# A change to a kernel

A Trainium2 kernel in raw Bass. Each change is traced through the code before it is run; then its result is given, and at the end why.

## The inputs

From the reference program:

~~~python
kernel_name = 'mk_adaln_ffn_d1_seqx_r8_8eb6b4'
_drawn_inputs = setup_inputs
def setup_inputs(seed: int=0):
    np.random.seed(seed)
    _w = jnp.asarray
    def _rec_inputs():
        import jax
        import jax.numpy as jnp
        _rk = jax.random.key(seed)
        x = -0.0003929 + 0.9999 * jax.random.normal(jax.random.fold_in(_rk, 1), (2, 512, 128), jnp.float32)
        _lenS = 512 - jax.random.randint(jax.random.fold_in(_rk, 7), (2,), 0, max(1, 512 // 4) + 1, jnp.int32)
        _lenS2 = 512 - jax.random.randint(jax.random.fold_in(_rk, 8), (2,), 0, max(1, 512 // 4) + 1, jnp.int32)
        cond_1024 = 0.00513981 + 1.0024 * jax.random.normal(jax.random.fold_in(_rk, 11), (2, 128), jnp.float32)
        return (x, cond_1024)
    x, cond_1024 = _rec_inputs()
    def _L0_cond_setup():
        import jax, jax.numpy as jnp
        import numpy as np
        key = jax.random.key(seed)
        k1, k2, k3, k4 = jax.random.split(key, 4)
        B, L, D = (32, 64, 128)
        scale = 1.0 / np.sqrt(D)
        return {'x': jax.random.normal(k1, (B, L, D), dtype=jnp.float32), 'h0': jax.random.normal(k2, (B, D), dtype=jnp.float32), 'Wx': jax.random.normal(k3, (D, D), dtype=jnp.float32) * scale, 'Wh': jax.random.normal(k4, (D, D), dtype=jnp.float32) * scale}
    _L0_cond_all = _L0_cond_setup()
    _L0_cond_in = {k: v for k, v in _L0_cond_all.items() if k in ('Wx', 'Wh')}
    del _L0_cond_all
    def _L0_ffn_setup():
        import jax, jax.numpy as jnp
        import numpy as np
        DIM = 128
        NUM_EXPERTS = 8
        EXPERT_DIM = 384
        B, S = (1, 256)
        key = jax.random.key(seed)
        ks = jax.random.split(key, 7)
        sd = 0.02
        x = jax.random.normal(ks[0], (B, S, DIM), dtype=jnp.float32)
        Wr = jax.random.normal(ks[1], (DIM, NUM_EXPERTS), dtype=jnp.float32) * sd
        br = jnp.zeros((NUM_EXPERTS,), dtype=jnp.float32)
        W1 = jax.random.normal(ks[2], (NUM_EXPERTS, DIM, EXPERT_DIM), dtype=jnp.float32) * sd
        b1 = jnp.zeros((NUM_EXPERTS, EXPERT_DIM), dtype=jnp.float32)
        W2 = jax.random.normal(ks[3], (NUM_EXPERTS, EXPERT_DIM, DIM), dtype=jnp.float32) * sd
        b2 = jnp.zeros((NUM_EXPERTS, DIM), dtype=jnp.float32)
        return {'x': x, 'Wr': Wr, 'br': br, 'W1': W1, 'b1': b1, 'W2': W2, 'b2': b2}
    _L0_ffn_all = _L0_ffn_setup()
    _L0_ffn_in = {k: v for k, v in _L0_ffn_all.items() if k in ('Wr', 'br', 'W1', 'b1', 'W2', 'b2')}
    del _L0_ffn_all
    return {'x': x, 'cond_1024': cond_1024, 'L0_cond_Wx': _L0_cond_in['Wx'], 'L0_cond_Wh': _L0_cond_in['Wh'], 'L0_ffn_Wr': _L0_ffn_in['Wr'], 'L0_ffn_br': _L0_ffn_in['br'], 'L0_ffn_W1': _L0_ffn_in['W1'], 'L0_ffn_b1': _L0_ffn_in['b1'], 'L0_ffn_W2': _L0_ffn_in['W2'], 'L0_ffn_b2': _L0_ffn_in['b2']}
def setup_inputs(seed=0):
    import zlib
    import numpy as np
    out = dict(_drawn_inputs(seed))
    spreads = {'L0_ffn_br': (0.0, 0.1), 'L0_ffn_b1': (0.0, 0.399), 'L0_ffn_b2': (0.0, 0.1)}
    factors = {'cond_1024': 8.0}
    for name, (base, spread) in spreads.items():
        noise = np.random.default_rng([zlib.crc32(name.encode()), seed]).standard_normal(out[name].shape)
        drawn = base * np.exp(spread * noise) if base else spread * noise
        out[name] = jnp.asarray(drawn.astype(out[name].dtype))
    for name, factor in factors.items():
        out[name] = (out[name] * factor).astype(out[name].dtype)
    return out
~~~

## The kernel

This version passes the check below. Lines that stand in the diff are not repeated here, as marked.

~~~python
import concourse.bass as bass
from concourse import mybir
from concourse.alu_op_type import AluOpType as ALU
# ... lines 4 to 17 stand in the diff
        def sb(name, shape, dt=F32):
            return ctx.enter_context(nc.sbuf_tensor(name, shape, dt))
        def ps(name, shape, dt=F32):
            return ctx.enter_context(nc.psum_tensor(name, shape, dt))
        def sem(name):
            return ctx.enter_context(nc.semaphore(name))
        x_sb = sb("x_sb", [N, NCH, D])
        cond_sb = sb("cond_sb", [B, D])
        Wx_sb = sb("Wx_sb", [D, D])
        Wh_sb = sb("Wh_sb", [D, D])
# ... lines 28 to 55 stand in the diff
        cond_loaded = sem("cond_loaded")
        wx_loaded = sem("wx_loaded")
        wh_loaded = sem("wh_loaded")
# ... lines 59 to 270 stand in the diff
def kernel(**inputs):
    import numpy as _np
    import concourse.bacc as _bacc
    from concourse import mybir as _mybir
    from concourse.bass_utils import run_bass_kernel_spmd as _run
    nc = _bacc.Bacc("TRN2", target_bir_lowering=False, num_devices=1)
    arrays, args = {}, []
    for name in _INS:
        a = _np.ascontiguousarray(inputs[name])
        arrays[f"in_{name}_dram"] = a
        args.append(nc.dram_tensor(f"in_{name}_dram", a.shape, _mybir.dt.from_np(a.dtype), kind="ExternalInput").ap())
    for i, (shape, dtype) in enumerate(_OUTS):
        dt = _mybir.dt.from_np(_np.dtype(dtype))
        args.append(nc.dram_tensor(f"out_{i}_dram", shape, dt, kind="ExternalOutput").ap())
    build(nc, *args)
    r = _run(nc, [arrays], core_ids=[0])
    got = tuple(r.results[0][f"out_{i}_dram"] for i in range(len(_OUTS)))
    return got[0]
~~~

## The check

Each version is built for the chip and then run in the instruction-level simulator with its race detector on. The run must end, and the outputs must be finite and agree with the reference within bounds. A version can fail by a data race, a semaphore race, a deadlock, NaN or inf, wrong values, a read of memory that it has not written, or a refusal by the build. The simulator fills memory that was never written with NaN and refuses most reads of bytes that still belong to an earlier tile. The race detector takes semaphore waits and drains, with what follows from them, as order. Queue order serves between TensorE's matmuls and transposes, except in the row-tile case below; on another engine it does not order a compute instruction's write after an earlier compute instruction's read, whatever the distance. It also counts as data races, when nothing orders them, two engines on one PSUM bank and 32-partition quadrant, reads included; two matmuls from different row tiles of one tiling mode into one bank and quadrant; and two Pool instructions in which different Q7 cores both read or both write the same 16 partitions, the cores being counted from each operand's start partition. A wait on an engine's compute instruction covers its earlier compute instructions. Most reads of SBUF or PSUM bytes last written under another tensor's name are refused, padding included.

## Change 1, to the kernel above

~~~diff
--- before.py
+++ after.py
@@ -4,14 +4,29 @@
 from contextlib import ExitStack
 F32 = mybir.dt.float32
 BF16 = mybir.dt.bfloat16
+F16 = mybir.dt.float16
 ACT = mybir.ActivationFunctionType
-AX = mybir.AxisListType
 B, T, D = 2, 512, 128
 E, H = 8, 384
 KB = H // 128
-C = 64
+C = 32
 N = B * C
 NCH = T // C
+UP = 2.0 ** 10
+S_MASK = 2
+S_HM = S_MASK + 2
+S_MM = S_HM + 2
+PER = 2
+MM1 = KB * E + KB
+MM2 = KB * E + 1
+S_GELU = [S_MM + ((k + 1) * (E + 1) - 1) // PER + 1 for k in range(KB)]
+S_TURN, S_STORE = 1, 2
+S_XT, S_XP = 3, 4
+S_XT0, S_XP0 = C - 6, C - 4
+S_W1 = 5
+assert S_W1 + 3 * E + 1 < C
+assert S_MM + (MM1 + MM2 - 1) // PER < C
+assert S_GELU[KB - 1] + 1 < S_MM + (MM1 + (KB - 1) * E) // PER
 def build(nc, x, cond, Wx, Wh, Wr, br, W1, b1, W2, b2, out):
     ctx = ExitStack()
     with ctx:
@@ -28,28 +43,56 @@
         Wr_sb = sb("Wr_sb", [D, E])
         br_sb = sb("br_sb", [N, E])
         W1_sb = sb("W1_sb", [D, E, H])
-        b1_sb = sb("b1_sb", [E, H])
         W2_sb = sb("W2_sb", [128, E, KB, D])
-        b2_sb = sb("b2_sb", [E, D])
+        b_sb = sb("b_sb", [128, H + D])
+        Wh_up = sb("Wh_up", [D, D])
+        Wh_rest = sb("Wh_rest", [D, D])
+        Wh_part = sb("Wh_part", [D, 3, D], BF16)
+        Wh_16 = sb("Wh_16", [D, D], F16)
+        Wr_up = sb("Wr_up", [D, E])
+        Wr_rest = sb("Wr_rest", [D, E])
+        Wr_part = sb("Wr_part", [D, 3, E], BF16)
+        Wr_16 = sb("Wr_16", [D, E], F16)
+        br_up = sb("br_up", [N, E])
+        W1_rest = sb("W1_rest", [D, E, H])
+        W1_part = sb("W1_part", [D, 3, E, H], BF16)
+        W1_16 = sb("W1_16", [D, E, H], F16)
+        W2_rest = sb("W2_rest", [128, E, KB, D])
+        W2_part = sb("W2_part", [128, 3, E, KB, D], BF16)
+        W2_16 = sb("W2_16", [128, E, KB, D], F16)
+        b_rest = sb("b_rest", [128, H + D])
+        b_part = sb("b_part", [128, H + D], BF16)
         ident = sb("ident", [128, 128])
         ident16 = sb("ident16", [128, 128], BF16)
         desc = sb("desc", [N, E])
-        xT = sb("xT", [D, NCH, N])
-        hT = sb("hT", [D, NCH + 1, B, C])
+        x_stage = sb("x_stage", [N, 2, D])
+        xT = sb("xT", [D, 2, N])
+        h0_up = sb("h0_up", [D, B])
+        hi = sb("hi", [D, 2, B, C], F16)
+        lo = sb("lo", [D, 2, B, C], F16)
+        extreme = sb("extreme", [128, 1 + KB])
         logit = sb("logit", [N, E])
-        top = sb("top", [N, 8])
+        top = sb("top", [N, 1])
         cand = sb("cand", [N, E])
         first = sb("first", [N, 1])
-        onehot = sb("onehot", [N, E], BF16)
-        onehotT = sb("onehotT", [E, N])
-        hm = sb("hm", [D, E, N])
+        onehot = sb("onehot", [128, 4, 32], BF16)
+        onehotT = sb("onehotT", [128, N], BF16)
+        mask_up = sb("mask_up", [128, E, N], F16)
+        mask_one = sb("mask_one", [128, E, N], F16)
+        hm_hi = sb("hm_hi", [D, E, N], F16)
+        hm_lo = sb("hm_lo", [D, E, N], F16)
         g = sb("g", [128, KB, N])
-        gm = sb("gm", [128, KB, E, N])
-        y_sb = sb("y_sb", [N, NCH, D])
+        g_hi = sb("g_hi", [128, KB, N], F16)
+        g_lo = sb("g_lo", [128, KB, N], F16)
+        gm_hi = sb("gm_hi", [128, KB, E, N], F16)
+        gm_lo = sb("gm_lo", [128, KB, E, N], F16)
+        yT = sb("yT", [D, N])
+        y_sb = sb("y_sb", [N, 2, D])
         pre = ps("pre", [128, 2, 512])
+        state = ps("state", [128, 256, B])
         mask = ps("mask", [128, E, N])
         z = ps("z", [128, 2, 512])
-        y = ps("y", [128, 512])
+        y = ps("y", [128, 4, 128])
         small = ps("small", [128, 4, 128])
         x0_loaded = sem("x0_loaded")
         x_loaded = sem("x_loaded")
@@ -59,212 +102,417 @@
         wr_loaded = sem("wr_loaded")
         w1_loaded = sem("w1_loaded")
         w2_loaded = sem("w2_loaded")
+        w2_first_loaded = sem("w2_first_loaded")
+        b_loaded = sem("b_loaded")
         ident_zeroed = sem("ident_zeroed")
         ident_ready = sem("ident_ready")
         ident16_ready = sem("ident16_ready")
         desc_ready = sem("desc_ready")
+        pads_zeroed = sem("pads_zeroed")
+        x_staged = sem("x_staged")
         xT_made = sem("xT_made")
         xT_ready = sem("xT_ready")
+        projected = sem("projected")
         h0_made = sem("h0_made")
         h0_ready = sem("h0_ready")
+        wh_up_ready = sem("wh_up_ready")
+        wh_split = sem("wh_split")
+        wh_16_ready = sem("wh_16_ready")
+        wr_split = sem("wr_split")
+        b_split = sem("b_split")
+        w1_cast = sem("w1_cast")
+        w1_rest = sem("w1_rest")
+        w2_split = sem("w2_split")
         summed = sem("summed")
         h_ready = sem("h_ready")
+        lo_ready = sem("lo_ready")
         logits_made = sem("logits_made")
         route_step = sem("route_step")
         onehot_ready = sem("onehot_ready")
         onehotT_made = sem("onehotT_made")
         onehotT_ready = sem("onehotT_ready")
         mask_made = sem("mask_made")
+        mask_up_ready = sem("mask_up_ready")
+        mask_one_ready = sem("mask_one_ready")
         hm_ready = sem("hm_ready")
         z_made = sem("z_made")
         g_ready = sem("g_ready")
+        g_lo_ready = sem("g_lo_ready")
         gm_ready = sem("gm_ready")
         y_made = sem("y_made")
+        yT_ready = sem("yT_ready")
+        y_turned = sem("y_turned")
         y_ready = sem("y_ready")
         stored = sem("stored")
         block = ctx.enter_context(nc.Block())
-        S_MASK = 5
-        S_MM1 = 9
-        S_MM2 = S_MM1 + KB * (E + 1) + 1
-        R = 5
-        def state(t):
-            k = t + C
-            return hT[:, k // C, :, k % C]
-        def pre_of(t):
-            return pre[:, t // C % 2, t % C:t % C + C + 1:C]
+        def columns(buf, q, s):
+            if buf is pre:
+                return pre[:, q, s:s + C + 1:C]
+            return buf[:, q, :, s]
+        def before(q, s):
+            return (q, s - 1) if s else (1 - q, C - 1)
         @block.sync
         def _(sp):
             for b in range(B):
                 sp.dma_start(x_sb[b * C:(b + 1) * C, 0, :], x[b, 0:C, :]).then_inc(x0_loaded, 16)
-            sp.dma_start(Wh_sb[:, :], Wh).then_inc(wh_loaded, 16)
+            sp.dma_start(W1_sb[:, :, :], W1.rearrange("e d h -> d e h")).then_inc(w1_loaded, 16)
             for b in range(B):
                 sp.dma_start(x_sb[b * C:(b + 1) * C, 1:NCH, :],
                              x[b, C:T, :].rearrange("(c s) d -> s c d", s=C)).then_inc(x_loaded, 16)
-            sp.dma_start(W1_sb[:, :, :], W1.rearrange("e d h -> d e h")).then_inc(w1_loaded, 16)
-            sp.dma_start(b1_sb[:, :], b1).then_inc(w1_loaded, 16)
             sp.dma_start(W2_sb[:, :, :, :].rearrange("p e k d -> p (e k) d"),
                          W2.rearrange("e (k p) d -> p (e k) d", p=128)).then_inc(w2_loaded, 16)
-            sp.dma_start(b2_sb[:, :], b2).then_inc(w2_loaded, 16)
-            for c in range(NCH):
+            def store(c, q):
                 sp.wait_ge(y_ready, c + 1)
                 for b in range(B):
                     sp.dma_start(out[b, c * C:(c + 1) * C, :],
-                                 y_sb[b * C:(b + 1) * C, c, :]).then_inc(stored, 16)
+                                 y_sb[b * C:(b + 1) * C, q, :]).then_inc(stored, 16)
+            for c in range(NCH):
+                store(c, c % 2)
             sp.wait_ge(stored, 16 * B * NCH)
         @block.gpsimd
         def _(pool):
+            def stage_x(c, q):
+                if c >= 2:
+                    pool.wait_ge(xT_made, c - 1)
+                nc.gpsimd.tensor_copy(x_stage[:, q, :], x_sb[:, c, :]).then_inc(x_staged, 1)
+            def split_w2(k):
+                w, rest = W2_sb[:, :, k, :], W2_rest[:, :, k, :]
+                nc.gpsimd.tensor_tensor(rest, w, W2_part[:, 0, :, k, :], ALU.subtract).then_inc(w2_split, 1)
+                nc.gpsimd.tensor_copy(W2_16[:, :, k, :], w).then_inc(w2_split, 1)
+                pool.wait_ge(w2_split, 4 * k + 1)
+                nc.gpsimd.tensor_copy(W2_part[:, 1, :, k, :], rest).then_inc(w2_split, 1)
+                pool.wait_ge(w2_split, 4 * k + 3)
+                nc.gpsimd.tensor_tensor(W2_part[:, 2, :, k, :], rest, W2_part[:, 1, :, k, :], ALU.subtract)\
+                  .then_inc(w2_split, 1)
             nc.gpsimd.memset(ident[:, :], 0.0).then_inc(ident_zeroed, 1)
+            nc.gpsimd.memset(b_sb[:, :], 0.0).then_inc(pads_zeroed, 1)
+            nc.gpsimd.memset(onehot[:, :, :], 0.0).then_inc(pads_zeroed, 1)
             pool.wait_ge(ident_zeroed, 1)
             nc.gpsimd.affine_select(out=ident[:, :], in_=ident[:, :], compare_op=ALU.not_equal, fill=1.0,
                                     base=0, pattern=[[-1, 128]], channel_multiplier=1).then_inc(ident_ready, 1)
+            pool.dma_start(Wr_sb[:, :], Wr).then_inc(wr_loaded, 16)
+            pool.dma_start(br_sb[:, :], br.rearrange("(o e) -> o e", o=1).to_broadcast([N, E])).then_inc(wr_loaded, 16)
+            pool.wait_ge(pads_zeroed, 2)
+            for i in range(3):
+                pool.dma_start(b_sb[32 * i:32 * i + E, 0:H], b1).then_inc(b_loaded, 16)
+                pool.dma_start(b_sb[32 * i:32 * i + E, H:H + D], b2).then_inc(b_loaded, 16)
+            pool.dma_start(W2_part[:, 0, :, :, :].rearrange("p e k d -> p (e k) d"),
+                           W2.rearrange("e (k p) d -> p (e k) d", p=128)).then_inc(w2_first_loaded, 16)
             for e in range(E):
                 last = nc.gpsimd.memset(desc[:, e:e + 1], float(E - e))
             last.then_inc(desc_ready, 1)
-        def hidden_gelu(act, c, k):
-            act.wait_ge(z_made, KB * c + k + 1)
-            nc.scalar.activation(g[:, k, :], z[:, k % 2, 0:N], ACT.Gelu).then_inc(g_ready, 1)
+            pool.wait_ge(x_loaded, 16 * B)
+            stage_x(1, 1)
+            pool.wait_ge(w2_loaded, 16)
+            pool.wait_ge(w2_first_loaded, 16)
+            split_w2(0)
+            stage_x(2, 0)
+            split_w2(1)
+            stage_x(3, 1)
+            split_w2(2)
+            for c in range(4, NCH):
+                stage_x(c, c % 2)
         @block.scalar
         def _(act):
+            def step(t, q, s):
+                act.wait_ge(summed, t + 1)
+                nc.scalar.activation(columns(hi, q, s), columns(pre, q, s), ACT.Tanh, scale=1 / UP)
+                nc.scalar.activation(state[:, 0, :], columns(pre, q, s), ACT.Tanh, scale=1 / UP).then_inc(h_ready, 1)
+            def ffn_slot(c, s):
+                if s == 0 and c > 0:
+                    take_y(c - 1)
+                if s == S_MASK + 1:
+                    act.wait_ge(mask_made, c + 1)
+                    nc.scalar.mul(mask_up[:, :, :], mask[:, :, :], UP).then_inc(mask_up_ready, 1)
+                for k in range(KB):
+                    if s == S_GELU[k]:
+                        act.wait_ge(z_made, KB * c + k + 1)
+                        nc.scalar.activation(g_hi[:, k, :], z[:, k % 2, 0:N], ACT.Gelu, scale=1 / UP)
+                        nc.scalar.activation(g[:, k, :], z[:, k % 2, 0:N], ACT.Gelu, scale=1 / UP)\
+                          .then_inc(g_ready, 1)
+            def take_y(c):
+                act.wait_ge(y_made, c + 1)
+                nc.scalar.mul(yT[:, :], y[:, 0, 0:N], 1 / UP).then_inc(yT_ready, 1)
+            def cast_w1(e, i):
+                if i == 0:
+                    nc.scalar.copy(W1_part[:, 0, e, :], W1_sb[:, e, :]).then_inc(w1_cast, 1)
+                elif i == 1:
+                    nc.scalar.copy(W1_16[:, e, :], W1_sb[:, e, :]).then_inc(w1_cast, 1)
+                else:
+                    act.wait_ge(w1_rest, 2 * e + 1)
+                    nc.scalar.copy(W1_part[:, 1, e, :], W1_rest[:, e, :]).then_inc(w1_cast, 1)
             act.dma_start(Wx_sb[:, :], Wx).then_inc(wx_loaded, 16)
+            act.dma_start(Wh_sb[:, :], Wh).then_inc(wh_loaded, 16)
             act.dma_start(cond_sb[:, :], cond).then_inc(cond_loaded, 16)
-            act.dma_start(Wr_sb[:, :], Wr).then_inc(wr_loaded, 16)
-            act.dma_start(br_sb[:, :], br.rearrange("(o e) -> o e", o=1).to_broadcast([N, E])).then_inc(wr_loaded, 16)
-            for t in range(T):
-                c, s = divmod(t, C)
-                act.wait_ge(summed, t + 1)
-                nc.scalar.activation(state(t), pre_of(t), ACT.Tanh).then_inc(h_ready, 1)
-                if c >= 1:
-                    k, r = divmod(s - 2 - S_MM1, E + 1)
-                    if r == E and 0 <= k < KB:
-                        hidden_gelu(act, c - 1, k)
-            for k in range(KB):
-                hidden_gelu(act, NCH - 1, k)
+            act.wait_ge(ident_ready, 1)
+            nc.scalar.activation(yT[:, 0:1], ident[:, 0:1], ACT.Gelu)
+            act.wait_ge(wh_loaded, 16)
+            nc.scalar.copy(Wh_16[:, :], Wh_sb[:, :]).then_inc(wh_16_ready, 1)
+            for c in range(NCH):
+                for s in range(C):
+                    step(c * C + s, c % 2, s)
+                    if c == 0:
+                        e, i = divmod(s - S_W1, 3)
+                        if 0 <= e < E:
+                            if e == 0 and i == 0:
+                                act.wait_ge(w1_loaded, 16)
+                            cast_w1(e, i)
+                    else:
+                        ffn_slot(c - 1, s)
+            for s in range(C):
+                ffn_slot(NCH - 1, s)
+            take_y(NCH - 1)
         @block.vector
         def _(dve):
+            def low_part(out, v, v_hi, by_product):
+                return nc.vector.tensor_tensor_reduce(out=out, in0=v, in1=v_hi, scale=UP, scalar=0.0,
+                                                      op0=ALU.subtract, op1=ALU.max, accum_out=extreme[:, by_product:by_product + 1])
+            def split_state(t, q, s):
+                dve.wait_ge(h_ready, t + 1)
+                low_part(columns(lo, q, s), state[:, 0, :], columns(hi, q, s), 0).then_inc(lo_ready, 1)
+            def ffn_slot(c, q, s):
+                chunk_hi = hi[:, q:q + 1, :, :].rearrange("p o b s -> p o (b s)").to_broadcast([D, E, N])
+                chunk_lo = lo[:, q:q + 1, :, :].rearrange("p o b s -> p o (b s)").to_broadcast([D, E, N])
+                if s == 0:
+                    dve.wait_ge(logits_made, c + 1)
+                    nc.vector.tensor_tensor_reduce(out=logit[:, :], in0=small[0:N, 0, 0:E], in1=br_up[:, :],
+                                                   scale=1.0, scalar=-3.0e38, op0=ALU.add, op1=ALU.max,
+                                                   accum_out=top[:, :]).then_inc(route_step, 1)
+                    dve.wait_ge(route_step, 3 * c + 1)
+                    nc.vector.scalar_tensor_tensor(cand[:, :], logit[:, :], top[:, 0:1], desc[:, :],
+                                                   ALU.is_equal, ALU.mult).then_inc(route_step, 1)
+                    dve.wait_ge(route_step, 3 * c + 2)
+                    nc.vector.tensor_reduce(first[:, :], cand[:, :], mybir.AxisListType.X, ALU.max)\
+                      .then_inc(route_step, 1)
+                elif s == 1:
+                    dve.wait_ge(route_step, 3 * c + 3)
+                    nc.vector.tensor_scalar(onehot[0:N, 0:3, 0:E],
+                                            cand[:, :].rearrange("p (o e) -> p o e", o=1).to_broadcast([N, 3, E]),
+                                            first[:, 0:1], None, ALU.is_equal).then_inc(onehot_ready, 1)
+                if s == S_STORE and c > 0:
+                    add_residual(c - 1, 1 - q)
+                if s == S_HM:
+                    dve.wait_ge(mask_up_ready, c + 1)
+                    nc.vector.tensor_tensor(hm_hi[:, :, :], mask_up[:, :, :], chunk_hi, ALU.mult).then_inc(hm_ready, 1)
+                    nc.vector.tensor_scalar(mask_one[:, :, :], mask_up[:, :, :], 1 / UP, None, ALU.mult)\
+                      .then_inc(mask_one_ready, 1)
+                elif s == S_HM + 1:
+                    dve.wait_ge(mask_one_ready, c + 1)
+                    nc.vector.tensor_tensor(hm_lo[:, :, :], mask_one[:, :, :], chunk_lo, ALU.mult).then_inc(hm_ready, 1)
+                elif s == S_HM + 2:
+                    dve.wait_ge(onehotT_made, c + 1)
+                    nc.vector.tensor_scalar(onehotT[:, :], small[:, 1, 0:N], UP, None, ALU.mult)\
+                      .then_inc(onehotT_ready, 1)
+                for k in range(KB):
+                    if s == S_GELU[k]:
+                        dve.wait_ge(g_ready, KB * c + k + 1)
+                        low_part(g_lo[:, k, :], g[:, k, :], g_hi[:, k, :], 1 + k).then_inc(g_lo_ready, 1)
+                        nc.vector.tensor_tensor(gm_hi[:, k, :, :], mask_up[:, :, :],
+                                                g_hi[:, k:k + 1, :].to_broadcast([128, E, N]), ALU.mult)\
+                          .then_inc(gm_ready, 1)
+                    elif s == S_GELU[k] + 1:
+                        dve.wait_ge(g_lo_ready, KB * c + k + 1)
+                        nc.vector.tensor_tensor(gm_lo[:, k, :, :], mask_one[:, :, :],
+                                                g_lo[:, k:k + 1, :].to_broadcast([128, E, N]), ALU.mult)\
+                          .then_inc(gm_ready, 1)
+            def add_residual(c, q):
+                dve.wait_ge(y_turned, c + 1)
+                if c >= 2:
+                    dve.wait_ge(stored, 16 * B * (c - 1))
+                nc.vector.tensor_tensor(y_sb[:, q, :], y[0:N, 1, :], x_sb[:, c, :], ALU.add).then_inc(y_ready, 1)
+            def take_xT(c, q):
+                dve.wait_ge(xT_made, c + 1)
+                nc.vector.tensor_scalar(xT[:, q, :], y[:, 2, 0:N], UP, None, ALU.mult).then_inc(xT_ready, 1)
+            def split_w1(e, i):
+                if i == 1:
+                    dve.wait_ge(w1_cast, 3 * e + 1)
+                    nc.vector.tensor_tensor(W1_rest[:, e, :], W1_sb[:, e, :], W1_part[:, 0, e, :], ALU.subtract)\
+                      .then_inc(w1_rest, 1)
+                elif i == 3:
+                    dve.wait_ge(w1_cast, 3 * e + 3)
+                    nc.vector.tensor_tensor(W1_part[:, 2, e, :], W1_rest[:, e, :], W1_part[:, 1, e, :], ALU.subtract)\
+                      .then_inc(w1_rest, 1)
             dve.wait_ge(ident_ready, 1)
             nc.vector.tensor_copy(ident16[:, :], ident[:, :]).then_inc(ident16_ready, 1)
+            take_xT(0, 0)
+            dve.wait_ge(h0_made, 1)
+            nc.vector.tensor_scalar(h0_up[:, :], y[:, 3, 0:B], UP, None, ALU.mult).then_inc(h0_ready, 1)
+            def split(w, rest, part, done, count):
+                nc.vector.tensor_scalar(part[0], w, UP, None, ALU.mult).then_inc(done, 1)
+                dve.wait_ge(done, count + 1)
+                nc.vector.scalar_tensor_tensor(rest, w, UP, part[0], ALU.mult, ALU.subtract).then_inc(done, 1)
+                dve.wait_ge(done, count + 2)
+                nc.vector.tensor_copy(part[1], rest).then_inc(done, 1)
+                dve.wait_ge(done, count + 3)
+                nc.vector.tensor_tensor(part[2], rest, part[1], ALU.subtract).then_inc(done, 1)
+            dve.wait_ge(pads_zeroed, 2)
+            dve.wait_ge(desc_ready, 1)
+            dve.wait_ge(wh_loaded, 16)
+            split(Wh_sb[:, :], Wh_rest[:, :], [Wh_part[:, i, :] for i in range(3)], wh_split, 0)
+            def first_chunk_slot(s):
+                if s == 1:
+                    dve.wait_ge(wr_loaded, 32)
+                    nc.vector.tensor_scalar(Wr_part[:, 0, :], Wr_sb[:, :], UP, None, ALU.mult).then_inc(wr_split, 1)
+                    nc.vector.tensor_scalar(br_up[:, :], br_sb[:, :], UP, None, ALU.mult).then_inc(wr_split, 1)
+                    nc.vector.tensor_copy(Wr_16[:, :], Wr_sb[:, :]).then_inc(wr_split, 1)
+                elif s == 2:
+                    dve.wait_ge(wr_split, 1)
+                    nc.vector.scalar_tensor_tensor(Wr_rest[:, :], Wr_sb[:, :], UP, Wr_part[:, 0, :],
+                                                   ALU.mult, ALU.subtract).then_inc(wr_split, 1)
+                    dve.wait_ge(wr_split, 4)
+                    nc.vector.tensor_copy(Wr_part[:, 1, :], Wr_rest[:, :]).then_inc(wr_split, 1)
+                elif s == 5:
+                    dve.wait_ge(wr_split, 5)
+                    nc.vector.tensor_tensor(Wr_part[:, 2, :], Wr_rest[:, :], Wr_part[:, 1, :], ALU.subtract)\
+                      .then_inc(wr_split, 1)
+                elif s == 7:
+                    dve.wait_ge(b_loaded, 16 * 6)
+                    nc.vector.tensor_copy(b_part[:, :], b_sb[:, :]).then_inc(b_split, 1)
+                elif s == 10:
+                    dve.wait_ge(b_split, 1)
+                    nc.vector.tensor_tensor(b_rest[:, 0:H], b_sb[:, 0:H], b_part[:, 0:H], ALU.subtract)\
+                      .then_inc(b_split, 1)
+                elif s == 13:
+                    nc.vector.tensor_tensor(b_rest[:, H:H + D], b_sb[:, H:H + D], b_part[:, H:H + D],
+                                            ALU.subtract).then_inc(b_split, 1)
+                elif s in (16, 19):
+                    i = 1 if s == 16 else 2
+                    dve.wait_ge(b_split, 3)
+                    nc.vector.tensor_copy(b_part[32 * i:32 * i + 32, :], b_rest[32 * i:32 * i + 32, :])\
+                      .then_inc(b_split, 1)
+                elif s == 22:
+                    dve.wait_ge(b_split, 5)
+                    nc.vector.tensor_tensor(b_part[64:96, :], b_rest[64:96, :], b_part[64:96, :], ALU.subtract)\
+                      .then_inc(b_split, 1)
             for c in range(NCH):
-                dve.wait_ge(xT_made, c + 1)
-                nc.vector.tensor_copy(xT[:, c, :], y[:, 0:N]).then_inc(xT_ready, 1)
-                if c == 0:
-                    dve.wait_ge(h0_made, 1)
-                    nc.vector.tensor_copy(state(-1), small[:, 2, 0:B]).then_inc(h0_ready, 1)
-            dve.wait_ge(wr_loaded, 32)
-            dve.wait_ge(desc_ready, 1)
-            for c in range(NCH):
-                dve.wait_ge(logits_made, c + 1)
-                nc.vector.tensor_tensor(logit[:, :], small[:, 0, 0:E], br_sb[:, :], ALU.add).then_inc(route_step, 1)
-                dve.wait_ge(route_step, 4 * c + 1)
-                nc.vector.max(top[:, :], logit[:, :]).then_inc(route_step, 1)
-                dve.wait_ge(route_step, 4 * c + 2)
-                nc.vector.scalar_tensor_tensor(cand[:, :], logit[:, :], top[:, 0:1], desc[:, :],
-                                               ALU.is_equal, ALU.mult).then_inc(route_step, 1)
-                dve.wait_ge(route_step, 4 * c + 3)
-                nc.vector.tensor_reduce(first[:, :], cand[:, :], AX.X, ALU.max).then_inc(route_step, 1)
-                dve.wait_ge(route_step, 4 * c + 4)
-                nc.vector.tensor_scalar(onehot[:, :], cand[:, :], first[:, 0:1], None,
-                                        ALU.is_equal).then_inc(onehot_ready, 1)
-                dve.wait_ge(onehotT_made, c + 1)
-                nc.vector.tensor_copy(onehotT[:, :], small[0:E, 1, :]).then_inc(onehotT_ready, 1)
-                dve.wait_ge(mask_made, c + 1)
-                nc.vector.tensor_tensor(hm[:, :, :], mask[:, :, :],
-                                        hT[:, c + 1:c + 2, :, :].rearrange("p o b s -> p o (b s)")
-                                        .to_broadcast([D, E, N]), ALU.mult).then_inc(hm_ready, 1)
-                for k in range(KB):
-                    dve.wait_ge(g_ready, KB * c + k + 1)
-                    nc.vector.tensor_tensor(gm[:, k, :, :], mask[:, :, :],
-                                            g[:, k:k + 1, :].to_broadcast([128, E, N]), ALU.mult).then_inc(gm_ready, 1)
-                dve.wait_ge(y_made, c + 1)
-                nc.vector.tensor_tensor(y_sb[:, c, :], y[:, 0:D], x_sb[:, c, :], ALU.add).then_inc(y_ready, 1)
+                for s in range(C):
+                    split_state(c * C + s, c % 2, s)
+                    if c == 0:
+                        for e in range(E):
+                            split_w1(e, s - S_W1 - 3 * e)
+                        first_chunk_slot(s)
+                    else:
+                        ffn_slot(c - 1, 1 - c % 2, s)
+                    if s == (S_XT if c else S_XT0) and c + 1 < NCH:
+                        take_xT(c + 1, 1 - c % 2)
+            for s in range(C):
+                ffn_slot(NCH - 1, 1, s)
+            add_residual(NCH - 1, 1)
         @block.tensor
         def _(pe):
-            def transpose_x(c):
-                if c >= 1:
-                    pe.wait_ge(xT_ready, c)
-                nc.tensor.transpose(y[:, 0:N], x_sb[:, c, :], ident[:, :]).then_inc(xT_made, 1)
-            def project_x(c):
+            def transpose_x(c, q):
+                if c == 0:
+                    nc.tensor.transpose(y[:, 2, 0:N], x_sb[:, 0, :], ident[0:N, 0:N]).then_inc(xT_made, 1)
+                else:
+                    pe.wait_ge(x_staged, c)
+                    nc.tensor.transpose(y[:, 2, 0:N], x_stage[:, q, :], ident[0:N, 0:N]).then_inc(xT_made, 1)
+            def project_x(c, q):
                 pe.wait_ge(xT_ready, c + 1)
-                nc.tensor.matmul(pre[:, c % 2, 0:N], Wx_sb[:, :], xT[:, c, :], start=True, stop=True)
-            def step(t):
-                c, s = divmod(t, C)
-                if t:
-                    pe.wait_ge(h_ready, t)
-                nc.tensor.matmul(pre_of(t), Wh_sb[:, :], state(t - 1), start=False, stop=True,
-                                 skip_group_check=True).then_inc(summed, 1)
-            def ffn_slot(c, s):
-                if s == 0:
-                    if c == 0:
-                        pe.wait_ge(wr_loaded, 32)
-                    pe.wait_ge(h_ready, C * (c + 1))
-                    nc.tensor.matmul(small[0:N, 0, 0:E], hT[:, c + 1, :, :].rearrange("p b s -> p (b s)"),
-                                     Wr_sb[:, :], start=True, stop=True).then_inc(logits_made, 1)
-                elif s == S_MASK:
-                    pe.wait_ge(onehot_ready, c + 1)
-                    nc.tensor.matmul(small[0:E, 1, :], onehot[:, :], ident16[:, :], start=True, stop=True)\
-                      .then_inc(onehotT_made, 1)
-                    for e in range(E // 2):
-                        nc.tensor.matmul(mask[:, e, :], onehot[:, e:e + 1].to_broadcast([N, 128]), ident16[:, :],
-                                         start=True, stop=True)
-                elif s == S_MASK + 1:
-                    for e in range(E // 2, E):
-                        last = nc.tensor.matmul(mask[:, e, :], onehot[:, e:e + 1].to_broadcast([N, 128]),
-                                                ident16[:, :], start=True, stop=True)
-                    last.then_inc(mask_made, 1)
-                elif S_MM1 <= s < S_MM1 + KB * (E + 1):
-                    k, e = divmod(s - S_MM1, E + 1)
-                    if c == 0 and k == 0 and e == 0:
-                        pe.wait_ge(w1_loaded, 32)
+                nc.tensor.matmul(pre[:, q, 0:N], Wx_sb[:, :], xT[:, q, :], start=True, stop=True)
+            def add(out, parts, v_hi, w_16, v_lo, start, stop):
+                for i in (0, 1, 2):
+                    nc.tensor.matmul(out, parts[i], v_hi, start=start and i == 0, stop=False)
+                return nc.tensor.matmul(out, w_16, v_lo, start=False, stop=stop)
+            def step(t, q, s):
+                def add_state(part, state_part):
+                    return nc.tensor.matmul(columns(pre, q, s), part, state_part, start=False, stop=True,
+                                            skip_group_check=True)
+                pe.wait_ge(h_ready, t)
+                for i in (2, 1, 0):
+                    add_state(Wh_part[:, i, :], columns(hi, *before(q, s)))
+                pe.wait_ge(lo_ready, t)
+                add_state(Wh_16[:, :], columns(lo, *before(q, s))).then_inc(summed, 1)
+            def product(c, n):
+                if n < MM1:
+                    k, e = divmod(n, E + 1)
+                    if e == 0 and k == 0:
+                        pe.wait_ge(hm_ready, 2 * (c + 1))
+                    elif e == 0 and k >= 2:
+                        pe.wait_ge(g_ready, KB * c + k - 1)
                     if e < E:
-                        if k == 0 and e == 0:
-                            pe.wait_ge(hm_ready, c + 1)
-                        elif k >= 2 and e == 0:
-                            pe.wait_ge(g_ready, KB * c + k - 1)
-                        nc.tensor.matmul(z[:, k % 2, 0:N], W1_sb[:, e, k * 128:(k + 1) * 128], hm[:, e, :],
-                                         start=(e == 0), stop=False)
+                        cols = slice(k * 128, (k + 1) * 128)
+                        add(z[:, k % 2, 0:N], [W1_part[:, i, e, cols] for i in range(3)], hm_hi[:, e, :],
+                            W1_16[:, e, cols], hm_lo[:, e, :], start=(e == 0), stop=False)
                     else:
                         if k == 0:
                             pe.wait_ge(onehotT_ready, c + 1)
-                        nc.tensor.matmul(z[:, k % 2, 0:N], b1_sb[:, k * 128:(k + 1) * 128], onehotT[:, :],
+                        nc.tensor.matmul(z[:, k % 2, 0:N], b_part[:, k * 128:(k + 1) * 128], onehotT[:, :],
                                          start=False, stop=True).then_inc(z_made, 1)
-                elif S_MM2 <= s < S_MM2 + 1 + KB * E:
-                    k, e = divmod(s - S_MM2, E)
-                    if c == 0 and k == 0 and e == 0:
-                        pe.wait_ge(w2_loaded, 32)
+                elif n < MM1 + MM2:
+                    k, e = divmod(n - MM1, E)
                     if k < KB:
                         if e == 0:
-                            pe.wait_ge(gm_ready, KB * c + k + 1)
-                        nc.tensor.matmul(y[:, 0:D], gm[:, k, e, :], W2_sb[:, e, k, :],
-                                         start=(k == 0 and e == 0), stop=False)
+                            pe.wait_ge(gm_ready, 2 * (KB * c + k + 1))
+                        add(y[:, 0, 0:N], [W2_part[:, i, e, k, :] for i in range(3)], gm_hi[:, k, e, :],
+                            W2_16[:, e, k, :], gm_lo[:, k, e, :], start=(k == 0 and e == 0), stop=False)
                     else:
-                        nc.tensor.matmul(y[:, 0:D], onehotT[:, :], b2_sb[:, :], start=False, stop=True)\
+                        nc.tensor.matmul(y[:, 0, 0:N], b_part[:, H:H + D], onehotT[:, :], start=False, stop=True)\
                           .then_inc(y_made, 1)
+            def turn_y(c):
+                pe.wait_ge(yT_ready, c + 1)
+                nc.tensor.transpose(y[0:N, 1, :], yT[:, :], ident[:, :]).then_inc(y_turned, 1)
+            def ffn_slot(c, q, s):
+                if s == 0:
+                    chunk_hi = hi[:, q, :, :].rearrange("p b s -> p (b s)")
+                    chunk_lo = lo[:, q, :, :].rearrange("p b s -> p (b s)")
+                    for i in range(3):
+                        nc.tensor.matmul(small[0:N, 0, 0:E], chunk_hi, Wr_part[:, i, :], start=(i == 0), stop=False)
+                    nc.tensor.matmul(small[0:N, 0, 0:E], chunk_lo, Wr_16[:, :], start=False, stop=True)\
+                      .then_inc(logits_made, 1)
+                if s == S_TURN and c > 0:
+                    turn_y(c - 1)
+                if s == S_MASK:
+                    pe.wait_ge(onehot_ready, c + 1)
+                    for e in range(E):
+                        last = nc.tensor.matmul(mask[:, e, :], onehot[:, 0, e:e + 1].to_broadcast([128, 128]),
+                                                ident16[:, 0:N], start=True, stop=True)
+                    last.then_inc(mask_made, 1)
+                elif s == S_MASK + 1:
+                    nc.tensor.matmul(small[:, 1, 0:N], onehot[:, :, :].rearrange("p i e -> p (i e)"),
+                                     ident16[:, 0:N], start=True, stop=True).then_inc(onehotT_made, 1)
+                elif s >= S_MM:
+                    for n in range(PER * (s - S_MM), PER * (s - S_MM + 1)):
+                        if c == 0 and n == 0:
+                            pe.wait_ge(w1_cast, 3 * E)
+                            pe.wait_ge(w1_rest, 2 * E)
+                            pe.wait_ge(b_split, 6)
+                        if c == 0 and n >= MM1 and (n - MM1) % E == 0 and (n - MM1) // E < KB:
+                            pe.wait_ge(w2_split, 4 * ((n - MM1) // E + 1))
+                        product(c, n)
             pe.wait_ge(ident_ready, 1)
             pe.wait_ge(x0_loaded, 16 * B)
-            transpose_x(0)
+            transpose_x(0, 0)
             pe.wait_ge(cond_loaded, 16)
-            nc.tensor.transpose(small[:, 2, 0:B], cond_sb[:, :], ident[0:B, 0:B]).then_inc(h0_made, 1)
+            pe.wait_ge(xT_ready, 1)
+            nc.tensor.transpose(y[:, 3, 0:B], cond_sb[:, :], ident[0:B, 0:B]).then_inc(h0_made, 1)
             pe.wait_ge(wx_loaded, 16)
-            project_x(0)
+            project_x(0, 0)
             pe.wait_ge(wh_loaded, 16)
             pe.wait_ge(h0_ready, 1)
+            nc.tensor.matmul(columns(pre, 0, 0), Wh_sb[:, :], h0_up[:, :], start=False, stop=True,
+                             skip_group_check=True).then_inc(summed, 1)
+            pe.wait_ge(wh_split, 4)
+            pe.wait_ge(wh_16_ready, 1)
             for c in range(NCH):
                 for s in range(C):
-                    step(c * C + s)
-                    if c == 0:
-                        j, r = divmod(s - 12, 6)
-                        if 0 <= j < NCH - 1:
-                            if r == 0:
-                                if j == 0:
-                                    pe.wait_ge(x_loaded, 16 * B)
-                                transpose_x(j + 1)
-                        if s == C - 1:
-                            pe.wait_ge(ident16_ready, 1)
-                    else:
-                        ffn_slot(c - 1, s)
-                    if s == C - 2 and c + 1 < NCH:
-                        project_x(c + 1)
+                    if c + s:
+                        step(c * C + s, c % 2, s)
+                    if c == 1 and s == 0:
+                        pe.wait_ge(wr_split, 6)
+                        pe.wait_ge(ident16_ready, 1)
+                    if c >= 1:
+                        ffn_slot(c - 1, 1 - c % 2, s)
+                    if c + 1 < NCH:
+                        if s == (S_XT if c else S_XT0):
+                            if c >= 2:
+                                pe.wait_ge(y_ready, c - 1)
+                            transpose_x(c + 1, 1 - c % 2)
+                        elif s == (S_XP if c else S_XP0):
+                            project_x(c + 1, 1 - c % 2)
+            pe.wait_ge(lo_ready, T)
             for s in range(C):
-                ffn_slot(NCH - 1, s)
+                ffn_slot(NCH - 1, 1, s)
+            turn_y(NCH - 1)
 _INS = ["x", "cond_1024", "L0_cond_Wx", "L0_cond_Wh", "L0_ffn_Wr", "L0_ffn_br", "L0_ffn_W1", "L0_ffn_b1",
         "L0_ffn_W2", "L0_ffn_b2"]
 _OUTS = [((B, T, D), "float32")]
~~~

### Trace

1. Hunks in order.
- Constants: `C = 32`, so N = 64 and NCH = 16. S_MASK 2, S_HM 4, S_MM 6, MM1 27, MM2 25, S_GELU = 11, 15, 20.
- Buffers: bf16/fp16 splits of the weights; `b_sb`, `b_part`; two-slot `hi`, `lo`, `xT`, `x_stage`, `y_sb`; new PSUM `state`; `y` becomes [128, 4, 128].
- Semaphores: new split, stage and turn counters.
- SP: loads reordered; stores read `y_sb[.., q, :]`.
- Pool: pads, bias DMAs, `stage_x`, `split_w2`.
- ACT: two tanh per step, `mask_up`, gelu, `take_y`, `cast_w1`.
- DVE: `low_part`, routing, masks, `add_residual` with a new wait on `stored`.
- PE: four matmuls per product, `turn_y`, transposes into `y`.

2. Asserts and space. 5 + 24 + 1 = 30 < 32; 6 + 51//2 = 31 < 32; 21 < 6 + 43//2 = 27. PSUM banks: pre 2, state 1, mask 8·64·4 = 2048 bytes = 1, z 2, y 1, small 1, total 8. The W1 and W2 families take 2·(12288·2 + 18432 + 6144) = 98304 bytes per partition; the other buffers add a few tens of KiB, far below 208 KiB.

3. Operands. Pool touches only SBUF, and the casting DMA into `W2_part` is issued from Pool. ACT writes fp32 into `state`. Each DVE instruction has at most one PSUM input, and `b_rest[64:96]` and `b_part[64:96]` start in the same quadrant. On a matmul with one bf16 and one fp16 operand the Trainium skill does not say; the verdict does not rest on it.

4. Recurrence. Can ACT overwrite `state[:, 0, :]` while DVE reads it? ACT step t waits `summed ≥ t+1`, and that matmul follows `pe.wait_ge(lo_ready, t)`, which is DVE's read of step t−1. The same chain orders successive writes of `extreme[:, 0:1]`. For t = 0, `summed` 1 comes from the `h0_up` matmul after `h0_ready`. For t = 32, `before(1, 0)` = (0, 31), the last column of chunk 0. Slot q of `hi` and `lo` is last read at slots 0, 4 and 5 of the next chunk and rewritten a chunk later, behind `lo_ready`. No gap here.

5. Bank `y`, run for loop chunk 2. ACT s=0 `take_y(0)` waits `y_made ≥ 1`. PE s=1 `turn_y(0)` waits `yT_ready ≥ 1`. DVE s=2 `add_residual(0, 0)` waits `y_turned ≥ 1`. PE s=3 waits `y_ready ≥ 1` before `transpose_x(3, 1)`. DVE `take_xT(3)` waits `xT_made ≥ 4`, and PE s=4 waits `xT_ready ≥ 4`. The W2 group opens at n = 27 (s = 19) and closes at n = 51 (s = 31), with no transpose in between to clear its bits. At start-up `pe.wait_ge(xT_ready, 1)` precedes the `cond` transpose. In the tail, `gm_ready` puts `add_residual(14)` before the last W2 group. One engine at a time holds the bank.

6. Banks `small`, `mask`, `z`. The logits are read at s=0; `small[:, 1]` is written at s=3 behind `onehot_ready` and read at s=6 behind `onehotT_made`. `mask` is read only by ACT after `mask_made`. For k = 2 the reuse of `z[:, 0]` waits `g_ready ≥ 3c+1`, the gelu of k = 0. All closed.

7. Can the slots deadlock? `z_made` comes at n = 8, 17, 26, that is s = 10, 14, 19, before the gelus at 11, 15, 20. `gm_ready` reaches 2, 4, 6 at s = 12, 16, 21 and is needed at s = 19, 23, 27. In chunk 0 ACT casts at s = 5+3e, 6+3e, 7+3e and DVE subtracts at 6+3e and 8+3e; totals 24 and 16 match `w1_cast ≥ 3 * E` and `w1_rest ≥ 2 * E`. `b_split` counts s = 7, 10, 13, 16, 19, 22, which makes 6; `wr_split` makes 3 + 2 + 1 = 6. `stage_x(3)` waits `xT_made ≥ 2`, given at chunk 0, s = 26, so `split_w2(2)` runs before chunk 1 needs `w2_split ≥ 12`. Every wait has its producer earlier.

8. Unwritten bytes. `onehot` and `b_sb` are zeroed in full, and DVE waits `pads_zeroed ≥ 2`; Pool waits the same before the bias DMAs. `b_part` is written in full at s=7. `small[:, 1, 0:N]` gets 128 rows from the 4·32 columns of `onehot`. `Wh_up` is never read.

9. Values. `Wh_part` carries UP against `hi`, and `Wh_16` meets `lo`, which carries UP; `xT` and `h0_up` carry UP; tanh scales by 1/UP. `hm_hi` is at most 1024 in magnitude, and `gm_hi` stays in fp16 range unless gelu exceeds about 64, which weights of 0.02 do not give. Rows 0, 32 and 64 of `b_part` hold the three bias parts and match the three copies in `onehot[0:N, 0:3, 0:E]`. The scales agree.

10. Load semaphores. `x0_loaded` 32, `x_loaded` 32, `wr_loaded` 32 and `b_loaded` 96 are each waited at the full count of all DMAs on them.

11. The semaphore `stored`. The passing code waited once, at the total. Now `add_residual` has `dve.wait_ge(stored, 16 * B * (c - 1))` before rewriting `y_sb[:, q, :]`. For c = 2 the wait is `stored ≥ 32`, meant as both DMAs of chunk 0, which read slot 0. Can other increments meet it? `store(1, 1)` is issued after `sp.wait_ge(y_ready, 2)` alone. `add_residual(1)` gives that value and, since `c >= 2` is false, waits on no store. Nothing therefore places the completion of chunk 0's stores before the issue of chunk 1's, which comes a whole chunk before the wait. Four DMAs, 64 counts, stand unordered on one semaphore, and the wait asks for 32.

12. Does the shared SP queue order them? The Trainium skill, "DMA: Bandwidth & Descriptors", states that completion is not first-in first-out per issuing engine, and that with two DMAs in flight on one semaphore the later one's early increments can fill the count before the earlier has finished. For c = 9 the wait is 256; the issue of store 8 follows only `stored ≥ 224`, so stores 7 and 8 are again unordered. The last trip, c = 15 with 448, has stores 13 and 14 in the same position. The wait can be met by different increments, and the rewrite of the `y_sb` slot is then unordered with the older store's read.

13. Weighing. Steps 2 to 10 found no refusal, deadlock, unwritten read or earlier race in the printed lines. The first fault is the wait `stored ≥ 32` in `add_residual(2)`, at loop chunk 4, slot 2; the missing order is in the code on every schedule, whatever the actual timing. The data race on `y_sb` follows from it and comes second. The forecast is a semaphore race.

Verdict before the run: it fails with a semaphore race (chance of passing: 20 in 100).

### Result

The version failed with a semaphore race.

~~~text
SemaphoreRace: DVE (I-2415) waits for semaphore $149 stored >= 32, which can be met by SP (I-59) (incremented it to 16), SP (I-60) (incremented it to 32) and also by SP (I-62) (incremented it to 48), SP (I-63) (incremented it to 64): on hardware the wait may pass after either.
~~~

## Trying a fix

Steps 11 and 12 found it: DVE I-2415 wants `stored >= 32`; SP I-59 and I-60 are likely chunk 0's stores, I-62 and I-63 chunk 1's. A repair must order each chunk's store increments after the preceding chunk's; a wait in `store` does so for all chunks on one semaphore.

~~~diff
--- before.py
+++ after.py
@@ -164,4 +164,6 @@
             def store(c, q):
                 sp.wait_ge(y_ready, c + 1)
+                if c > 0:
+                    sp.wait_ge(stored, 16 * B * c)
                 for b in range(B):
                     sp.dma_start(out[b, c * C:(c + 1) * C, :],
~~~

Before store c is issued, SP has seen 32·c, the full count of every DMA issued so far. The DVE wait for 32·(c−1) counts stores 0 to c−2, and store c−1 now comes after those increments. SP waits only on stores already issued, so no cycle of waits arises. The counts and space stay as they were. What remains is a fault the message hid, chiefly the numerics or the mixed 16-bit matmuls. Chance of passing: 88 in 100.

The patched version passed the check.

The pass confirms that the unordered counts were the fault and that no second fault hid behind it in the simulator; the patched version was not run on a chip. The patch cures it but adds more order than needed: it gives up the overlap between stores of successive chunks, and the wait at c = 15 protects no later partial wait. "A repair must order" is too strong: increments ordered after the DVE wait are safe too.

## Why change 1 failed

An increment that a wait does not count is safe when it is ordered after the wait or after the increments that the wait counted. The DMA rule is the Trainium skill's, "DMA: Bandwidth & Descriptors": a later DMA's increments can fill a shared count early. Before the change, `.then_inc(stored, 16)` was safe because `y_sb` had a slot per chunk and the sole wait was the total.

A chip is exposed too: an early pass lets DVE overwrite a slot still being read. The older store has a chunk's head start; how often the early pass would occur is unknown (not run).

The trace in hindsight. Steps 11 and 12 decided it, and the values 256, 224 and 448 recount correctly. The second fault of step 13, the unordered rewrite of `y_sb`, has the same cause and is absent from the patched version. Step 3's open doubt on matmuls mixing bf16 and fp16 operands is settled for the build and simulator, since the patched version keeps those lines; on a chip it is not run. The remainder of step 2's SBUF total was an estimate, not a sum; the build accepted it. The "four matmuls per product" of step 1 hold for the weight products only: each bias product is one matmul, which does not touch the verdict.

To carry over. When a buffer read by DMA stores becomes a ring of reused slots and gains a wait below the final total, list every DMA on that semaphore that can be issued before the wait passes. If a DMA that the wait does not count is among them and is not ordered after the counted increments, the count does not prove that the older store has finished.
